# A change to a kernel

A Trainium2 kernel in raw Bass. Each change is traced through the code before it is run; then its result is given, and at the end why.

## The inputs

From the reference program:

~~~python
kernel_name = 'mk_xattn_seq_d1_seqx_r4_e9e1e8'
~~~

The reference program's inputs, by name, type and shape:

~~~text
x: float32 [4, 1024, 256]
ctx_1024: float32 [4, 77, 256]
L0_xattn_Wq: float32 [256, 256]
L0_xattn_Wkv: float32 [512, 256]
L0_xattn_Wo: float32 [256, 256]
L0_xattn_bo: float32 [256]
L0_xattn_ln_q_g: float32 [256]
L0_xattn_ln_q_b: float32 [256]
L0_xattn_ln_kv_g: float32 [256]
L0_xattn_ln_kv_b: float32 [256]
L0_xattn_W1: float32 [1024, 256]
L0_xattn_b1: float32 [1024]
L0_xattn_W2: float32 [256, 1024]
L0_xattn_b2: float32 [256]
~~~

## The kernel

This version passes the check below. Parts that the changes do not touch are left out, as marked.

~~~python
from contextlib import ExitStack
import concourse.bass as bass
from concourse import mybir
F32 = mybir.dt.float32
F32R = mybir.dt.float32r
ALU = mybir.AluOpType
ACT = mybir.ActivationFunctionType
AX = mybir.AxisListType
P = 128
B, NQ, NK, D = 4, 1024, 77, 256
H = 16
HD = D // H
DFF = 4 * D
C = 512
QT = C // P
KT = D // P
FT = DFF // P
NC = B * NQ // C
CPB = NQ // C
HPT = P // HD
NP = H // 2
QPT = P // 32
# ... lines 23 to 25 left out
EPS = 1e-5
GQ, BQ, GKV, BKV, B1 = 0, KT, 2 * KT, 3 * KT, 4 * KT
NPAR = 4 * KT + FT
# ... lines 29 to 32 left out
def first(c):
    return isinstance(c[0], int) and c == (0, 0)
def upto(c, n, k=0):
    i, u = c
    return i * (2 * n) + (n * u + k)
def build(nc, x, ctx_in, wqT, wkvT, woT, w1T, w2T, params, bo_d, b2_d, out):
    x_d = x.rearrange("b (h q p) d -> (b h) p q d", q=QT, p=P)
    out_d = out.rearrange("b (h q p) d -> (b h) p q d", q=QT, p=P)
    es = ExitStack()
    with es:
        def sb(name, shape, dt=F32):
            return es.enter_context(nc.sbuf_tensor(name, shape, dt))
        def sem(name):
            return es.enter_context(nc.semaphore(name))
        wq = [sb(f"wq_{s}", [P, KT, D], F32R) for s in ("hi", "lo")]
        wo = [sb(f"wo_{s}", [P, KT, D], F32R) for s in ("hi", "lo")]
        w1 = [sb(f"w1_{s}", [P, KT, DFF], F32R) for s in ("hi", "lo")]
        w2 = [sb(f"w2_{s}", [P, FT, D], F32R) for s in ("hi", "lo")]
        par = sb("par", [P, NPAR])
        q_bias = sb("q_bias", [P, KT])
        bo_row = sb("bo_row", [P, D])
        b2_row = sb("b2_row", [P, D])
        ident = sb("ident", [P, P])
        head_mask = sb("head_mask", [P, HPT])
        pick = sb("pick", [H, H, NK])
        neg_half = sb("neg_half", [P, QT])
        eps = sb("eps", [P, QT])
        k_split = [sb(f"k_{s}", [P, KT, B * NK], F32R) for s in ("hi", "lo")]
        k_diag = [sb(f"k_diag_{s}", [P, KT, HPT, NK], F32R) for s in ("hi", "lo")]
        k_stack = sb("k_stack", [KROWS, H, NK], F32R)
        v_all = sb("v_all", [NK, B, D])
        v_ones = sb("v_ones", [NK, H, 2, HD])
        xs = [sb(f"x_{u}", [P, QT, D]) for u in range(2)]
        stats = sb("stats", [P, QT, 6])
# ... lines 67 to 72 stand in the diff
        q_stack = sb("q_stack", [KROWS, NP, C], F32R)
        neg_max = sb("neg_max", [P, QT, H])
        neg_max_t = sb("neg_max_t", [H, C], F32R)
        probs = sb("probs", [P, PTR, 2, C])
        o_raw = sb("o_raw", [P, QT, C])
        rsum = sb("rsum", [P, QT, H])
        o_nat = xn
        x2 = [sb(f"x2_{u}", [P, QT, D]) for u in range(2)]
        x2t = [sb(f"x2t_{s}", [P, KT, C], F32R) for s in ("hi", "lo")]
        h_full = sb("h_full", [P, FT, C])
        h = [sb(f"h_{s}", [P, FT, C], F32R) for s in ("hi", "lo")]
        q_stack_v = q_stack[:, :, :].rearrange("p (t g) n -> p t g n", t=KT)
        k_stack_v = k_stack[:, :, :].rearrange("p (t g e) k -> p t g (e k)", t=KT, e=2)
        k_diag_v = [kd[:, :, :, :].rearrange("p t (g e) k -> p t g (e k)", e=2) for kd in k_diag]
        w1_raw = h_full[:, 0:4, :].rearrange("p f n -> p (f n)").rearrange("p (k n) -> p k n", k=KT)
        w2_raw = h_full[:, 4:8, :].rearrange("p f n -> p (f n)").rearrange("p (f n) -> p f n", f=FT)
        pv_flat = probs[:, :, :, :].rearrange("p a b n -> p (a b n)")
        wkv_raw = pv_flat[:, 0:1024].rearrange("p (k n) -> p k n", k=KT)
        wq_raw = pv_flat[:, 1024:1536].rearrange("p (k n) -> p k n", k=KT)
        wo_raw = pv_flat[:, 1536:2048].rearrange("p (k n) -> p k n", k=KT)
        or_flat = o_raw[:, :, :].rearrange("p a n -> p (a n)")
        ctx = or_flat[0:NK, 0:B * D].rearrange("p (b n) -> p b n", b=B)
        ctx_t = or_flat[:, B * D:B * D + KT * B * NK].rearrange("p (k n) -> p k n", k=KT)
        ps = es.enter_context(nc.psum_tensor("ps", [P, 8, 512], F32))
# ... lines 97 to 102 stand in the diff
            ident_zeroed ident_ready mask_set mask_low mask_ready pick_zeroed pick_ready pick_loaded half_set
# ... lines 104 to 110 stand in the diff
            ot_ps rsum_ready o_nat_ready at_ps o_hi_ready o_lo_ready op_ps x2_ready
            x2t_ps x2_hi_ready x2_lo_ready x2b_ready h_ps h_full_ready h_hi_ready h_lo_ready
            y_ps y_ready""".split()
        S = {n: sem(n) for n in names}
        x_loaded = [sem(f"x_loaded_{u}") for u in range(2)]
        out_stored = [sem(f"out_stored_{u}") for u in range(2)]
        block = es.enter_context(nc.Block())
        FIRST = (0, 0)
        Q_DMAS, K_DMAS = 3 * QPT + 1, 3 * QPT
# ... lines 120 to 125 stand in the diff
                down = step(c, -2) if p is None or p >= 2 else None
                nxt = step(c, 1) if p is None or p + 1 < NC else None
# ... lines 128 to 134 stand in the diff
                for u in range(2):
                    phase((i, u))
            for p in range(6, NC + 2):
                phase((p // 2, p % 2), p)
        @block.sync
        def _(sp):
# ... lines 141 to 149 stand in the diff
                if down is not None:
                    i, u = down
                    sp.wait_ge(S["y_ready"], upto(down, 2, 2))
                    sp.dma_start(out_d[i * 2 + u], x2[u][:]).then_inc(out_stored[u], 16)
            def part2(tail, front, up, new_batch):
                if front is None:
                    return
# ... lines 157 to 163 stand in the diff
                                         f32(k_diag_v[s][32 * g:32 * g + 32, :, g, :])
                                         ).then_inc(S["k_stack_loaded"], 16)
                for r, s, ready in ((0, 0, "q_hi_ready"), (2, 0, "q_hi_ready"), (1, 1, "q_lo_ready")):
                    sp.wait_ge(S[ready], upto(front, KT, KT))
                    for g in range(QPT):
                        sp.dma_start(f32(q_stack_v[32 * r:32 * r + 32, :, g, :]), f32(qt[s][32 * g:32 * g + 32, :, :])
                                     ).then_inc(S["q_stack_loaded"], 16)
                sp.wait_ge(S["mt_ready"], upto(front, 1, 1))
                sp.dma_start(f32(q_stack[96:KROWS, :, :]),
                             f32(neg_max_t[:]).unsqueeze(1).broadcast_to([H, NP, C])
                             ).then_inc(S["q_stack_loaded"], 16)
                i, u = step(front, 1)
# ... lines 176 to 181 stand in the diff
        @block.gpsimd
        def _(pool):
            pool.memset(ident[:], 0.0).then_inc(S["ident_zeroed"], 1)
            pool.memset(head_mask[:], 1.0).then_inc(S["mask_set"], 1)
            pool.memset(pick[:], 0.0).then_inc(S["pick_zeroed"], 1)
            pool.memset(neg_half[:], -0.5).then_inc(S["half_set"], 1)
            pool.memset(eps[:], EPS).then_inc(S["half_set"], 1)
            pool.memset(v_ones[:], 1.0).then_inc(S["v_set"], 1)
# ... lines 190 to 193 left out
            pool.affine_select(out=head_mask[:], in_=head_mask[:], compare_op=ALU.is_ge, fill=0.0, base=0,
                               pattern=[[-HD, HPT]], channel_multiplier=1).then_inc(S["mask_low"], 1)
            pool.wait_ge(S["mask_low"], 1)
            pool.affine_select(out=head_mask[:], in_=head_mask[:], compare_op=ALU.is_ge, fill=0.0,
                               base=HD - 1, pattern=[[HD, HPT]], channel_multiplier=-1
                               ).then_inc(S["mask_ready"], 1)
            pool.wait_ge(S["pick_zeroed"], 1)
            pool.affine_select(out=pick[:], in_=pick[:], compare_op=ALU.not_equal, fill=1.0, base=0,
# ... lines 202 to 216 stand in the diff
                                   ALU.add).then_inc(S["xbo_ready"], 1)
# ... lines 218 to 232 stand in the diff
                    pool.wait_ge(S["x2t_ps"], upto(tail, KT, KT))
                    pool.tensor_tensor(x2[u][:], x2[u][:], b2_row[:].unsqueeze(1).broadcast_to([P, QT, D]),
                                       ALU.add).then_inc(S["x2b_ready"], 1)
# ... lines 236 to 253 stand in the diff
                if first(core):
                    act.wait_ge(S["wq_lo_ready"], KT)
                    act.wait_ge(S["wo_lo_ready"], 1)
                for g in range(NP):
                    act.wait_ge(S["st_ps"], upto(core, NP, g + 1))
                    if g >= PTR:
# ... lines 260 to 265 stand in the diff
                        return
                    for f in fs:
                        if f == 0:
                            if first(up):
                                act.wait_ge(S["w1_lo_ready"], 1)
                                act.wait_ge(S["w2_lo_ready"], 1)
                            else:
                                act.wait_ge(S["h_lo_ready"], upto(step(up, -1), FT // 2, FT // 2))
# ... lines 274 to 303 stand in the diff
                        act.wait_ge(S["at_ps"], upto(tail, KT, k + 1))
                        act.activation(xt[0][:, k, :], BANK[AB[k]], ACT.Copy).then_inc(S["o_hi_ready"], 1)
                silu(3, 4, 5, 6, 7)
                if tail is not None:
                    for k in range(KT):
                        act.wait_ge(S["x2t_ps"], upto(tail, KT, k + 1))
                        act.activation(x2t[0][:, k, :], BANK[AB[k]], ACT.Copy).then_inc(S["x2_hi_ready"], 1)
            phases(act, part1, part2)
        @block.vector
        def _(dve):
            dve.wait_ge(S["ctx_loaded"], 16)
            for b in range(B):
# ... lines 316 to 326 stand in the diff
                for q in range(QT):
                    dve.bn_stats(stats[:, q, :], xs[u][:, q, :]).then_inc(S["stats_ready"], 1)
                dve.wait_ge(S["stats_ready"], upto(c, QT, QT))
            def mean_var(c):
                for q in range(QT):
                    dve.bn_aggr(mv[:, q, :], stats[:, q, :]).then_inc(S["mv_ready"], 1)
            def normalise(c):
                _, u = c
                dve.wait_ge(S["rstd_ready"], upto(c, 1, 1))
# ... lines 336 to 356 stand in the diff
                                  ).then_inc(S["wq_hi_ready"], 1)
            for k in range(KT):
                dve.wait_ge(S["wq_hi_ready"], k + 1)
# ... lines 360 to 369 stand in the diff
                t = slice(2 * g, 2 * g + 2)
# ... lines 371 to 373 left out
                dve.tensor_tensor(h[1][:, t, :], h_full[:, t, :], f32(h[0][:, t, :]), ALU.subtract
                                  ).then_inc(S["h_lo_ready"], 1)
            def save_o(c, *js):
                if c is not None:
                    for j in js:
                        dve.wait_ge(S["pv_ps"], upto(c, QT, j + 1))
                        dve.tensor_copy(o_raw[:, j, :], BANK[AB[j % 2]]).then_inc(S["o_raw_ready"], 1)
            def part1(core, down, nxt):
                if nxt is not None:
                    stats_of(nxt)
                if down is not None:
# ... lines 385 to 394 stand in the diff
                    for s in range(2):
                        dve.wait_ge(S["y_ps"], upto(down, 2, s + 1))
                        y = x2[u][:, 2 * s:2 * s + 2, :]
# ... lines 398 to 424 stand in the diff
                        o_v = BANK[AB[q % 2]].rearrange("p (h e d) -> p h e d", h=H, e=2)
                        dve.reciprocal(rsum[:, q, :], o_v[:, :, 1, 0]).then_inc(S["rsum_ready"], 1)
                        dve.wait_ge(S["rsum_ready"], upto(tail, QT, q + 1))
                        dve.tensor_tensor(o_nat[:, q, :].rearrange("p (h d) -> p h d", h=H), o_v[:, :, 0, :],
                                          rsum[:, q, :].unsqueeze(2).broadcast_to([P, H, HD]), ALU.mult
                                          ).then_inc(S["o_nat_ready"], 1)
# ... lines 431 to 448 stand in the diff
                    i, u = tail
                    if not (isinstance(i, int) and i == 0):
                        dve.wait_ge(out_stored[u], i * 16)
                    dve.wait_ge(S["xbo_ready"], upto(tail, 1, 1))
                    for s in range(2):
                        dve.wait_ge(S["op_ps"], upto(tail, 2, s + 1))
                        q = slice(2 * s, 2 * s + 2)
# ... lines 456 to 466 stand in the diff
                    for k in range(KT):
                        dve.wait_ge(S["x2_hi_ready"], upto(tail, KT, k + 1))
                        dve.tensor_tensor(x2t[1][:, k, :], BANK[AB[k]], f32(x2t[0][:, k, :]), ALU.subtract
                                          ).then_inc(S["x2_lo_ready"], 1)
            phases(dve, part1, part2)
        @block.tensor
        def _(pe):
            def turn(dst, src, n=P):
                return pe.transpose(dst, src, ident[0:n, 0:n])
            pe.wait_ge(S["ident_ready"], 1)
            for k in range(KT):
                for b in range(B):
# ... lines 479 to 505 stand in the diff
                if j == 0 and not first(core):
                    pe.wait_ge(S["x2_lo_ready"], upto(step(core, -1), KT, KT))
                if j >= 2:
                    pe.wait_ge(S["o_raw_ready"], upto(core, QT, j - 1))
                pe.wait_ge(S["exp_ready"], upto(core, NP, 2 * j + 2))
                for n in range(4):
                    last = pe.matmul(BANK[AB[j % 2]][32 * n:32 * n + 32, :],
                                     v_ones[:, 4 * j + n, :, :].rearrange("k e d -> k (e d)"),
                                     probs[0:NK, (2 * j + n // 2) % PTR, n % 2, :], start=True, stop=True,
                                     tile_position=(0, 32 * n))
                last.then_inc(S["pv_ps"], 1)
            def part1(core, down, nxt):
                def down_tile(f):
# ... lines 519 to 526 left out
                    for s in range(2):
                        for q in range(2):
                            for n, (a, w) in enumerate(SPLITS):
                                last = pe.matmul(BANK[CD[s]][:, q * D:(q + 1) * D],
# ... lines 531 to 533 left out
                        if f == FT - 1:
                            last.then_inc(S["y_ps"], 1)
                down_tile(0)
                down_tile(1)
                for g in range(NP):
                    if core is not None:
                        if g == 0:
                            pe.wait_ge(S["q_stack_loaded"], upto(core, Q_DMAS * 16, Q_DMAS * 16))
                            if first(core):
                                pe.wait_ge(S["pick_loaded"], 16)
                            if core[1] == 0:
                                pe.wait_ge(S["k_stack_loaded"], core[0] * (K_DMAS * 16) + K_DMAS * 16)
                        if g >= 2:
                            pe.wait_ge(S["exp_ready"], upto(core, NP, g - 1))
                        for e in range(2):
# ... lines 549 to 554 stand in the diff
                        values(core, (g - 3) // 2)
            def part2(tail, front, up, new_batch):
                def up_tiles(*fs):
                    if up is None:
                        return
                    for f in fs:
                        if f == 0:
                            pe.wait_ge(S["x2_lo_ready"], upto(up, KT, KT))
# ... lines 563 to 569 stand in the diff
                        for n, (w, a) in enumerate(SPLITS):
                            for k in range(KT):
                                last = pe.matmul(BANK[CD[f % 2]], w1[w][:, k, f * P:(f + 1) * P], x2t[a][:, k, :],
                                                 start=(n == 0 and k == 0), stop=(n == 2 and k == KT - 1))
                        last.then_inc(S["h_ps"], 1)
                def turn_o(*qs):
                    if tail is None:
                        return
                    for q in qs:
# ... lines 579 to 581 left out
                            pe.wait_ge(S["o_nat_ready"], upto(tail, QT, q - 1))
# ... lines 583 to 630 stand in the diff
                    for k in range(KT):
                        for q in range(QT):
# ... lines 633 to 639 stand in the diff
                    pe.wait_ge(S["o_lo_ready"], upto(tail, KT, KT))
                    for s in range(2):
                        for q in range(2):
                            m = 0
                            for a, w in SPLITS:
                                for k in range(KT):
                                    last = pe.matmul(BANK[AB[s]][:, q * D:(q + 1) * D],
                                                     xt[a][:, k, (2 * s + q) * P:(2 * s + q + 1) * P], wo[w][:, k, :],
                                                     start=(m == 0), stop=(m == 3 * KT - 1))
# ... lines 649 to 665 stand in the diff
                    for k in range(KT):
                        for q in range(QT):
                            last = turn(BANK[AB[k]][:, q * P:(q + 1) * P], x2[u][:, q, k * P:(k + 1) * P])
                        last.then_inc(S["x2t_ps"], 1)
            phases(pe, part1, part2)
# ... lines 671 to 694 left out
~~~

## The check

Each version is built for the chip and then run in the instruction-level simulator with its race detector on. The run must end, and the outputs must be finite and agree with the reference within bounds. A version can fail by a data race, a semaphore race, a deadlock, NaN or inf, wrong values, a read of memory that it has not written, or a refusal by the build. The simulator fills memory that was never written with NaN and refuses most reads of bytes that still belong to an earlier tile.

## Change 1, to the kernel above

~~~diff
--- before.py
+++ after.py
@@ -67,6 +67,8 @@
         mv = sb("mv", [P, QT, 2])
         var_eps = sb("var_eps", [P, QT])
         rstd = sb("rstd", [P, QT])
+        ctx_mv = sb("ctx_mv", [NK, B, 2])
+        ctx_rstd = sb("ctx_rstd", [NK, B])
         xn = sb("xn", [P, QT, D])
         xt = [sb(f"xt_{s}", [P, KT, C], F32R) for s in ("hi", "lo")]
         qt = [sb(f"qt_{s}", [P, KT, C], F32R) for s in ("hi", "lo")]
@@ -97,6 +99,7 @@
         PAIR = [ps[:, 0:2, :], ps[:, 2:4, :]]
         BANK = {"A": ps[:, 4, :], "B": ps[:, 5, :], "C": ps[:, 6, :], "D": ps[:, 7, :]}
         AB, CD = "AB", "CD"
+        CD_BANKS = [BANK["C"], BANK["D"]]
         TURNED = [PAIR[0][:, 0, :], PAIR[1][:, 0, :]]
         PROJ = [PAIR[0][:, 1, :], PAIR[1][:, 1, :]]
         names = """ctx_loaded wkv_loaded wq_loaded wo_loaded w1_loaded w2_loaded par_loaded rows_loaded
@@ -104,7 +107,7 @@
             v_set ctx_stats ctx_mv ctx_var ctx_rstd ctx_normed ctx_ps ctx_t_ready
             kd_ps kd_hi_ready kd_lo_ready vd_ps v_ready qb_ps qb_ready wq_hi_ready wq_lo_ready
             wo_hi_ready wo_lo_ready w1_hi_ready w1_lo_ready w2_hi_ready w2_lo_ready
-            k_diag_ready k_stack_loaded v_ones_ready
+            k_diag_hi_ready k_diag_lo_ready k_stack_loaded v_ones_ready
             stats_ready mv_ready var_ready rstd_ready xn_ready xbo_ready
             xt_ps xt_hi_ready xt_lo_ready q_ps q_hi_ready q_lo_ready q_stack_loaded
             s_ps max_ready mt_ps mt_ready st_ps exp_ready pv_ps o_raw_ready
@@ -120,6 +123,8 @@
         SPLITS = ((0, 0), (0, 1), (1, 0))
         def f32(ap):
             return ap.bitcast(F32)
+        def early(front):
+            return front is not None and isinstance(front[0], int) and front in ((0, 1), (1, 0))
         def phases(eng, part1, part2):
             def phase(c, p=None):
                 core = c if p is None or p < NC else None
@@ -128,7 +133,6 @@
                 up = step(c, -1) if p is None or 1 <= p <= NC else None
                 part1(core, down, nxt)
                 part2(core, nxt, up, c[1] == 1)
-            part2(None, FIRST, None, True)
             for p in (0, 1):
                 phase((0, p), p)
             with eng.Fori(1, 3) as i:
@@ -141,9 +145,9 @@
             sp.dma_start(ctx, ctx_in.rearrange("b k d -> k b d")).then_inc(S["ctx_loaded"], 16)
             sp.dma_start(xs[0][:], x_d[0]).then_inc(x_loaded[0], 16)
             sp.dma_start(wq_raw, wqT).then_inc(S["wq_loaded"], 16)
+            sp.dma_start(xs[1][:], x_d[1]).then_inc(x_loaded[1], 16)
             sp.dma_start(w1_raw, w1T).then_inc(S["w1_loaded"], 16)
             sp.dma_start(w2_raw, w2T).then_inc(S["w2_loaded"], 16)
-            sp.dma_start(xs[1][:], x_d[1]).then_inc(x_loaded[1], 16)
             sp.wait_ge(S["pick_ready"], 1)
             sp.dma_start(f32(k_stack[96:KROWS, :, :]), pick[:]).then_inc(S["pick_loaded"], 16)
             def part1(core, down, nxt):
@@ -157,7 +161,9 @@
                 if tail is not None:
                     sp.wait_ge(S["st_ps"], upto(tail, NP, NP))
                 if new_batch:
-                    sp.wait_ge(S["k_diag_ready"], front[0] * 4 + 4)
+                    if first(front):
+                        sp.wait_ge(S["k_diag_hi_ready"], KT)
+                    sp.wait_ge(S["k_diag_lo_ready"], front[0] * KT + KT)
                     for r, s in enumerate((0, 0, 1)):
                         for g in range(QPT):
                             sp.dma_start(f32(k_stack_v[32 * r:32 * r + 32, :, g, :]),
@@ -176,6 +182,7 @@
                 if tail is not None and not (isinstance(i, int) and i * 2 + u >= NC):
                     sp.wait_ge(S["x2_ready"], upto(tail, 2, 2))
                     sp.dma_start(xs[u][:], x_d[i * 2 + u]).then_inc(x_loaded[u], 16)
+            part2(None, FIRST, None, True)
             phases(sp, part1, part2)
             for u in range(2):
                 sp.wait_ge(out_stored[u], 16 * (NC // 2))
@@ -202,15 +209,16 @@
                                pattern=[[-1, H], [0, NK]], channel_multiplier=1).then_inc(S["pick_ready"], 1)
             pool.wait_ge(S["half_set"], 2)
             pool.wait_ge(S["ctx_mv"], B)
-            pool.tensor_scalar(var_eps[0:NK, :], mv[0:NK, :, 1], EPS, None, ALU.add).then_inc(S["ctx_var"], 1)
+            pool.tensor_scalar(var_eps[0:NK, :], ctx_mv[:, :, 1], EPS, None, ALU.add).then_inc(S["ctx_var"], 1)
             pool.wait_ge(S["ctx_var"], 1)
-            pool.tensor_tensor(rstd[0:NK, :], var_eps[0:NK, :], neg_half[0:NK, :], ALU.pow
+            pool.tensor_tensor(ctx_rstd[:], var_eps[0:NK, :], neg_half[0:NK, :], ALU.pow
                                ).then_inc(S["ctx_rstd"], 1)
             def norm(c):
                 pool.wait_ge(S["mv_ready"], upto(c, QT, QT))
                 pool.tensor_tensor(var_eps[:], mv[:, :, 1], eps[:], ALU.add).then_inc(S["var_ready"], 1)
                 pool.wait_ge(S["var_ready"], upto(c, 1, 1))
                 pool.tensor_tensor(rstd[:], var_eps[:], neg_half[:], ALU.pow).then_inc(S["rstd_ready"], 1)
+            def add_bo(c):
                 pool.wait_ge(S["xn_ready"], upto(c, QT, QT))
                 _, u = c
                 pool.tensor_tensor(xs[u][:], xs[u][:], bo_row[:].unsqueeze(1).broadcast_to([P, QT, D]),
@@ -218,15 +226,32 @@
             def lo(dst, raw, hi, ready, done):
                 pool.wait_ge(S[ready], 1)
                 pool.tensor_tensor(dst, raw, hi, ALU.subtract).then_inc(S[done], 1)
+            def spread_keys(s, b):
+                for t in range(KT):
+                    kd = f32(k_split[s][:, t, bass.ds(b * NK, NK)])
+                    pool.tensor_tensor(k_diag[s][:, t, :, :], kd.unsqueeze(1).broadcast_to([P, HPT, NK]),
+                                       head_mask[:].unsqueeze(2).broadcast_to([P, HPT, NK]), ALU.mult
+                                       ).then_inc(S[("k_diag_hi_ready", "k_diag_lo_ready")[s]], 1)
+            norm(FIRST)
+            pool.wait_ge(S["mask_ready"], 1)
+            pool.wait_ge(S["kd_lo_ready"], KT)
+            spread_keys(1, 0)
             pool.wait_ge(S["rows_loaded"], 32)
-            norm(FIRST)
             lo(wo[1][:], wo_raw, f32(wo[0][:]), "wo_hi_ready", "wo_lo_ready")
             norm((0, 1))
+            add_bo(FIRST)
             lo(w1[1][:], w1_raw, f32(w1[0][:]), "w1_hi_ready", "w1_lo_ready")
             lo(w2[1][:], w2_raw, f32(w2[0][:]), "w2_hi_ready", "w2_lo_ready")
+            add_bo((0, 1))
             def part1(core, down, nxt):
                 if nxt is not None and not (isinstance(nxt[0], int) and nxt[0] == 0):
                     norm(nxt)
+                    add_bo(nxt)
+                if nxt is not None and nxt[1] == 0:
+                    pool.wait_ge(S["s_ps"], upto(core, QT * KT, QT * KT))
+                    pool.wait_ge(S["k_stack_loaded"], nxt[0] * (K_DMAS * 16))
+                    spread_keys(0, nxt[0])
+                    spread_keys(1, nxt[0])
             def part2(tail, front, up, new_batch):
                 if tail is not None:
                     _, u = tail
@@ -236,18 +261,38 @@
             phases(pool, part1, part2)
         @block.scalar
         def _(act):
+            act.dma_start(par[:], params).then_inc(S["par_loaded"], 16)
             act.dma_start(wkv_raw, wkvT).then_inc(S["wkv_loaded"], 16)
-            act.dma_start(par[:], params).then_inc(S["par_loaded"], 16)
             act.dma_start(wo_raw, woT).then_inc(S["wo_loaded"], 16)
             act.dma_start(bo_row[:], bo_d).then_inc(S["rows_loaded"], 16)
             act.dma_start(b2_row[:], b2_d).then_inc(S["rows_loaded"], 16)
+            def place_values(b):
+                act.activation(v_ones[:, :, 0, :],
+                               v_all[:, bass.ds(b, 1), :].rearrange("k o (h d) -> k (o h) d", d=HD), ACT.Copy
+                               ).then_inc(S["v_ones_ready"], 1)
+            def turned_hi(c, banks):
+                for k in range(KT):
+                    act.wait_ge(S["xt_ps"], upto(c, KT, k + 1))
+                    act.activation(xt[0][:, k, :], banks[k], ACT.Copy).then_inc(S["xt_hi_ready"], 1)
+            def queries_hi(c, banks):
+                for t in range(KT):
+                    act.wait_ge(S["q_ps"], upto(c, KT, t + 1))
+                    act.activation(qt[0][:, t, :], banks[t], ACT.Identity, bias=q_bias[:, t:t + 1]
+                                   ).then_inc(S["q_hi_ready"], 1)
+            turned_hi(FIRST, TURNED)
+            act.wait_ge(S["qb_ready"], 1)
+            queries_hi(FIRST, PROJ)
+            act.wait_ge(S["wo_loaded"], 16)
+            act.activation(wo[0][:], wo_raw, ACT.Copy).then_inc(S["wo_hi_ready"], 1)
             for b in range(B):
                 act.wait_ge(S["vd_ps"], b + 1)
-                act.activation(v_all[:, b, :], BANK["AB"[b % 2]][0:NK, 0:D], ACT.Copy).then_inc(S["v_ready"], 1)
-            def weights_hi():
-                for w, raw, name in ((wo, wo_raw, "wo"), (w1, w1_raw, "w1"), (w2, w2_raw, "w2")):
-                    act.wait_ge(S[name + "_loaded"], 16)
-                    act.activation(w[0][:], raw, ACT.Copy).then_inc(S[name + "_hi_ready"], 1)
+                act.activation(v_all[:, b, :], BANK[AB[b % 2]][0:NK, 0:D], ACT.Copy).then_inc(S["v_ready"], 1)
+            act.wait_ge(S["v_set"], 1)
+            act.wait_ge(S["v_ready"], B)
+            place_values(0)
+            for w, raw, name in ((w1, w1_raw, "w1"), (w2, w2_raw, "w2")):
+                act.wait_ge(S[name + "_loaded"], 16)
+                act.activation(w[0][:], raw, ACT.Copy).then_inc(S[name + "_hi_ready"], 1)
             def part1(core, down, nxt):
                 if core is None:
                     return
@@ -260,6 +305,10 @@
                         act.wait_ge(S["pv_ps"], upto(core, QT, (g - PTR) // 2 + 1))
                     act.activation(probs[0:NK, g % PTR, :, :], PAIR[g % 2][0:NK], ACT.Exp, scale=SCALE
                                    ).then_inc(S["exp_ready"], 1)
+                    if early(nxt) and g == 1:
+                        turned_hi(nxt, CD_BANKS)
+                    if early(nxt) and g == 5:
+                        queries_hi(nxt, CD_BANKS)
             def part2(tail, front, up, new_batch):
                 def silu(*fs):
                     if up is None:
@@ -274,30 +323,14 @@
                         act.wait_ge(S["h_ps"], upto(up, FT, f + 1))
                         act.activation(h_full[:, f, :], BANK[CD[f % 2]], ACT.Silu,
                                        bias=par[:, B1 + f:B1 + f + 1]).then_inc(S["h_full_ready"], 1)
-                if front is not None:
-                    if new_batch:
-                        b = front[0]
-                        if tail is None:
-                            act.wait_ge(S["v_set"], 1)
-                            act.wait_ge(S["v_ready"], B)
-                        else:
-                            act.wait_ge(S["pv_ps"], upto(tail, QT, QT))
-                        act.activation(v_ones[:, :, 0, :],
-                                       v_all[:, bass.ds(b, 1), :].rearrange("k o (h d) -> k (o h) d", d=HD), ACT.Copy
-                                       ).then_inc(S["v_ones_ready"], 1)
-                    for k in range(KT):
-                        act.wait_ge(S["xt_ps"], upto(front, KT, k + 1))
-                        act.activation(xt[0][:, k, :], TURNED[k], ACT.Copy).then_inc(S["xt_hi_ready"], 1)
+                if front is not None and new_batch:
+                    act.wait_ge(S["pv_ps"], upto(tail, QT, QT))
+                    place_values(front[0])
+                if front is not None and not early(front):
+                    turned_hi(front, TURNED)
                 silu(0, 1)
-                if front is not None:
-                    if tail is None:
-                        act.wait_ge(S["qb_ready"], 1)
-                    for t in range(KT):
-                        act.wait_ge(S["q_ps"], upto(front, KT, t + 1))
-                        act.activation(qt[0][:, t, :], PROJ[t], ACT.Identity, bias=q_bias[:, t:t + 1]
-                                       ).then_inc(S["q_hi_ready"], 1)
-                if tail is None and front is not None:
-                    weights_hi()
+                if front is not None and not early(front):
+                    queries_hi(front, PROJ)
                 silu(2)
                 if tail is not None:
                     for k in range(KT):
@@ -316,11 +349,7 @@
                 dve.bn_stats(stats[0:NK, b, :], ctx[:, b, :]).then_inc(S["ctx_stats"], 1)
             for b in range(B):
                 dve.wait_ge(S["ctx_stats"], b + 1)
-                dve.bn_aggr(mv[0:NK, b, :], stats[0:NK, b, :]).then_inc(S["ctx_mv"], 1)
-            dve.wait_ge(S["ctx_rstd"], 1)
-            for b in range(B):
-                dve.tensor_scalar(ctx[:, b, :], ctx[:, b, :], mv[0:NK, b, 0:1], rstd[0:NK, b:b + 1],
-                                  ALU.subtract, ALU.mult).then_inc(S["ctx_normed"], 1)
+                dve.bn_aggr(ctx_mv[:, b, :], stats[0:NK, b, :]).then_inc(S["ctx_mv"], 1)
             def stats_of(c):
                 i, u = c
                 dve.wait_ge(x_loaded[u], i * 16 + 16)
@@ -336,21 +365,37 @@
                 for q in range(QT):
                     dve.tensor_scalar(xn[:, q, :], xs[u][:, q, :], mv[:, q, 0:1], rstd[:, q:q + 1],
                                       ALU.subtract, ALU.mult).then_inc(S["xn_ready"], 1)
+            def turned_lo(c, banks, k):
+                dve.wait_ge(S["xt_hi_ready"], upto(c, KT, k + 1))
+                dve.tensor_tensor(xt[1][:, k, :], banks[k], f32(xt[0][:, k, :]), ALU.subtract
+                                  ).then_inc(S["xt_lo_ready"], 1)
+            def queries_lo(c, banks, t):
+                dve.wait_ge(S["q_hi_ready"], upto(c, KT, t + 1))
+                dve.scalar_tensor_tensor(out=qt[1][:, t, :], in0=banks[t], scalar=q_bias[:, t:t + 1],
+                                         in1=f32(qt[0][:, t, :]), op0=ALU.add, op1=ALU.subtract
+                                         ).then_inc(S["q_lo_ready"], 1)
+            def find_max(c, q):
+                for t in range(KT):
+                    dve.wait_ge(S["s_ps"], upto(c, QT * KT, KT * q + t + 1))
+                    dve.tensor_reduce(neg_max[:, q, HPT * t:HPT * t + HPT].rearrange("p (a h) -> p a h", a=2),
+                                      PAIR[t][:, :, 0:HPT // 2 * NK].rearrange("p a (h k) -> p a h k", k=NK),
+                                      AX.X, ALU.max, negate=True).then_inc(S["max_ready"], 1)
+            def turned_max(c):
+                dve.wait_ge(S["mt_ps"], upto(c, 1, 1))
+                dve.tensor_copy(neg_max_t[:], TURNED[0][0:H, :]).then_inc(S["mt_ready"], 1)
+            dve.wait_ge(S["ctx_mv"], B)
             stats_of(FIRST)
             mean_var(FIRST)
+            dve.wait_ge(S["ctx_rstd"], 1)
+            for b in range(B):
+                dve.tensor_scalar(ctx[:, b, :], ctx[:, b, :], ctx_mv[:, b, 0:1], ctx_rstd[:, b:b + 1],
+                                  ALU.subtract, ALU.mult).then_inc(S["ctx_normed"], 1)
+            normalise(FIRST)
             dve.wait_ge(S["par_loaded"], 16)
             for k in range(KT):
                 dve.wait_ge(S["ctx_ps"], k + 1)
                 dve.tensor_scalar(ctx_t[:, k, :], BANK[AB[k]][:, 0:B * NK], par[:, GKV + k:GKV + k + 1],
                                   par[:, BKV + k:BKV + k + 1], ALU.mult, ALU.add).then_inc(S["ctx_t_ready"], 1)
-            normalise(FIRST)
-            for t in range(KT):
-                dve.wait_ge(S["kd_ps"], t + 1)
-                dve.tensor_copy(k_split[0][:, t, :], BANK[CD[t]][:, 0:B * NK]).then_inc(S["kd_hi_ready"], 1)
-            for t in range(KT):
-                dve.wait_ge(S["kd_hi_ready"], t + 1)
-                dve.tensor_tensor(k_split[1][:, t, :], BANK[CD[t]][:, 0:B * NK], f32(k_split[0][:, t, :]),
-                                  ALU.subtract).then_inc(S["kd_lo_ready"], 1)
             dve.wait_ge(S["wq_loaded"], 16)
             for k in range(KT):
                 dve.tensor_scalar(wq[0][:, k, :], wq_raw[:, k, :], par[:, GQ + k:GQ + k + 1], None, ALU.mult
@@ -360,10 +405,28 @@
                 dve.scalar_tensor_tensor(out=wq[1][:, k, :], in0=wq_raw[:, k, :], scalar=par[:, GQ + k:GQ + k + 1],
                                          in1=f32(wq[0][:, k, :]), op0=ALU.mult, op1=ALU.subtract
                                          ).then_inc(S["wq_lo_ready"], 1)
+            for k in range(KT):
+                turned_lo(FIRST, TURNED, k)
             dve.wait_ge(S["qb_ps"], 1)
-            dve.tensor_copy(q_bias[:], BANK["C"][:, 0:KT]).then_inc(S["qb_ready"], 1)
+            dve.tensor_copy(q_bias[:], BANK["A"][:, 0:KT]).then_inc(S["qb_ready"], 1)
+            for t in range(KT):
+                dve.wait_ge(S["kd_ps"], t + 1)
+                dve.tensor_copy(k_split[0][:, t, :], BANK[CD[t]][:, 0:B * NK]).then_inc(S["kd_hi_ready"], 1)
+            for t in range(KT):
+                dve.wait_ge(S["kd_hi_ready"], t + 1)
+                dve.tensor_tensor(k_split[1][:, t, :], BANK[CD[t]][:, 0:B * NK], f32(k_split[0][:, t, :]),
+                                  ALU.subtract).then_inc(S["kd_lo_ready"], 1)
             dve.wait_ge(S["mask_ready"], 1)
-            dve.wait_ge(S["kd_lo_ready"], KT)
+            for t in range(KT):
+                kd = f32(k_split[0][:, t, 0:NK])
+                dve.tensor_tensor(k_diag[0][:, t, :, :], kd.unsqueeze(1).broadcast_to([P, HPT, NK]),
+                                  head_mask[:].unsqueeze(2).broadcast_to([P, HPT, NK]), ALU.mult
+                                  ).then_inc(S["k_diag_hi_ready"], 1)
+            for t in range(KT):
+                queries_lo(FIRST, PROJ, t)
+            for q in range(QT):
+                find_max(FIRST, q)
+            turned_max(FIRST)
             def split_h(c, g):
                 if g == 0 and not first(c):
                     dve.wait_ge(S["y_ps"], upto(step(c, -1), 2, 2))
@@ -385,10 +448,17 @@
                     split_h(down, 3)
                 if nxt is not None:
                     mean_var(nxt)
+                if early(nxt):
+                    normalise(nxt)
+                    for k in range(KT):
+                        turned_lo(nxt, CD_BANKS, k)
                 save_o(core, 0)
-                if nxt is not None:
+                if nxt is not None and not early(nxt):
                     normalise(nxt)
                 save_o(core, 1)
+                if early(nxt):
+                    for t in range(KT):
+                        queries_lo(nxt, CD_BANKS, t)
                 if down is not None:
                     _, u = down
                     dve.wait_ge(S["x2b_ready"], upto(down, 1, 1))
@@ -398,27 +468,10 @@
                         dve.tensor_tensor(y, BANK[CD[s]].rearrange("p (q d) -> p q d", q=2), y, ALU.add
                                           ).then_inc(S["y_ready"], 1)
             def part2(tail, front, up, new_batch):
-                def find_max(q):
-                    for t in range(KT):
-                        dve.wait_ge(S["s_ps"], upto(front, QT * KT, KT * q + t + 1))
-                        dve.tensor_reduce(neg_max[:, q, HPT * t:HPT * t + HPT].rearrange("p (a h) -> p a h", a=2),
-                                          PAIR[t][:, :, 0:HPT // 2 * NK].rearrange("p a (h k) -> p a h k", k=NK),
-                                          AX.X, ALU.max, negate=True).then_inc(S["max_ready"], 1)
-                if front is not None:
-                    if new_batch:
-                        b = front[0]
-                        for s in range(2):
-                            for t in range(KT):
-                                kd = f32(k_split[s][:, t, bass.ds(b * NK, NK)])
-                                dve.tensor_tensor(k_diag[s][:, t, :, :], kd.unsqueeze(1).broadcast_to([P, HPT, NK]),
-                                                  head_mask[:].unsqueeze(2).broadcast_to([P, HPT, NK]), ALU.mult
-                                                  ).then_inc(S["k_diag_ready"], 1)
                 for k in range(KT):
                     save_o(tail, 2 + k)
-                    if front is not None:
-                        dve.wait_ge(S["xt_hi_ready"], upto(front, KT, k + 1))
-                        dve.tensor_tensor(xt[1][:, k, :], TURNED[k], f32(xt[0][:, k, :]), ALU.subtract
-                                          ).then_inc(S["xt_lo_ready"], 1)
+                    if front is not None and not early(front):
+                        turned_lo(front, TURNED, k)
                 if tail is not None:
                     for q in range(QT):
                         dve.wait_ge(S["ot_ps"], upto(tail, QT, q + 1))
@@ -431,18 +484,18 @@
                 if up is not None:
                     split_h(up, 0)
                 if front is not None:
-                    for t in range(KT):
-                        dve.wait_ge(S["q_hi_ready"], upto(front, KT, t + 1))
-                        dve.scalar_tensor_tensor(out=qt[1][:, t, :], in0=PROJ[t], scalar=q_bias[:, t:t + 1],
-                                                 in1=f32(qt[0][:, t, :]), op0=ALU.add, op1=ALU.subtract
-                                                 ).then_inc(S["q_lo_ready"], 1)
+                    if early(front):
+                        find_max(front, 0)
+                    else:
+                        for t in range(KT):
+                            queries_lo(front, PROJ, t)
                 if tail is not None:
                     for k in range(KT):
                         dve.wait_ge(S["o_hi_ready"], upto(tail, KT, k + 1))
                         dve.tensor_tensor(xt[1][:, k, :], BANK[AB[k]], f32(xt[0][:, k, :]), ALU.subtract
                                           ).then_inc(S["o_lo_ready"], 1)
                 if front is not None:
-                    find_max(0)
+                    find_max(front, 1 if early(front) else 0)
                 if up is not None:
                     split_h(up, 1)
                 if tail is not None:
@@ -456,11 +509,9 @@
                         dve.tensor_tensor(x2[u][:, q, :], BANK[AB[s]].rearrange("p (q d) -> p q d", q=2),
                                           xs[u][:, q, :], ALU.add).then_inc(S["x2_ready"], 1)
                 if front is not None:
-                    find_max(1)
-                    find_max(2)
-                    find_max(3)
-                    dve.wait_ge(S["mt_ps"], upto(front, 1, 1))
-                    dve.tensor_copy(neg_max_t[:], TURNED[0][0:H, :]).then_inc(S["mt_ready"], 1)
+                    for q in range(2 if early(front) else 1, QT):
+                        find_max(front, q)
+                    turned_max(front)
                 if up is not None:
                     split_h(up, 2)
                 if tail is not None:
@@ -479,27 +530,65 @@
                     pe.wait_ge(S["ctx_normed"], b + 1)
                     last = turn(BANK[AB[k]][:, b * NK:(b + 1) * NK], ctx[:, b, k * P:(k + 1) * P], NK)
                 last.then_inc(S["ctx_ps"], 1)
+            def turn_x(c, banks, k):
+                pe.wait_ge(S["xn_ready"], upto(c, QT, QT))
+                for q in range(QT):
+                    last = turn(banks[k][:, q * P:(q + 1) * P], xn[:, q, k * P:(k + 1) * P])
+                last.then_inc(S["xt_ps"], 1)
+            def project_q(c, banks):
+                pe.wait_ge(S["xt_lo_ready"], upto(c, KT, KT))
+                for t in range(KT):
+                    for n, (w, a) in enumerate(SPLITS):
+                        for k in range(KT):
+                            last = pe.matmul(banks[t], wq[w][:, k, t * P:(t + 1) * P], xt[a][:, k, :],
+                                             start=(n == 0 and k == 0), stop=(n == 2 and k == KT - 1))
+                    last.then_inc(S["q_ps"], 1)
+            def scores(c, q, new_batch):
+                for t in range(KT):
+                    if q > 0:
+                        pe.wait_ge(S["max_ready"], upto(c, QT * KT, KT * (q - 1) + t + 1))
+                    else:
+                        pe.wait_ge(S["q_lo_ready"], upto(c, KT, t + 1))
+                        if new_batch:
+                            pe.wait_ge(S["k_diag_hi_ready"], c[0] * KT + t + 1)
+                    for a in range(2):
+                        last = pe.matmul(PAIR[t][:, a, 0:HPT // 2 * NK], qt[0][:, t, q * P:(q + 1) * P],
+                                         k_diag[0][:, t, HPT // 2 * a:HPT // 2 * (a + 1), :],
+                                         start=True, stop=True)
+                    last.then_inc(S["s_ps"], 1)
+            def turn_max(c):
+                pe.wait_ge(S["max_ready"], upto(c, QT * KT, QT * KT))
+                for q in range(QT):
+                    last = turn(TURNED[0][0:H, q * P:(q + 1) * P], neg_max[:, q, :])
+                last.then_inc(S["mt_ps"], 1)
+            for k in range(KT):
+                turn_x(FIRST, TURNED, k)
             pe.wait_ge(S["ctx_t_ready"], KT)
+            pe.wait_ge(S["wq_loaded"], 16)
+            pe.wait_ge(S["par_loaded"], 16)
+            for t in range(KT):
+                for k in range(KT):
+                    last = pe.matmul(BANK["A"][:, t:t + 1], wq_raw[:, k, t * P:(t + 1) * P],
+                                     par[:, BQ + k:BQ + k + 1], start=(k == 0), stop=(k == KT - 1))
+            last.then_inc(S["qb_ps"], 1)
             pe.wait_ge(S["wkv_loaded"], 16)
             for t in range(KT):
                 for k in range(KT):
                     last = pe.matmul(BANK[CD[t]][:, 0:B * NK], wkv_raw[:, k, t * P:(t + 1) * P], ctx_t[:, k, :],
                                      start=(k == 0), stop=(k == KT - 1))
                 last.then_inc(S["kd_ps"], 1)
-            for b in range(B):
-                if b >= 2:
-                    pe.wait_ge(S["v_ready"], b - 1)
+            pe.wait_ge(S["wq_lo_ready"], KT)
+            project_q(FIRST, PROJ)
+            pe.wait_ge(S["qb_ready"], 1)
+            for q in range(QT):
+                scores(FIRST, q, True)
+                if q >= 2:
+                    pe.wait_ge(S["v_ready"], q - 1)
                 for k in range(KT):
-                    last = pe.matmul(BANK[AB[b % 2]][0:NK, 0:D], ctx_t[:, k, b * NK:(b + 1) * NK],
+                    last = pe.matmul(BANK[AB[q % 2]][0:NK, 0:D], ctx_t[:, k, q * NK:(q + 1) * NK],
                                      wkv_raw[:, k, D:2 * D], start=(k == 0), stop=(k == KT - 1))
                 last.then_inc(S["vd_ps"], 1)
-            pe.wait_ge(S["wq_loaded"], 16)
-            pe.wait_ge(S["kd_lo_ready"], KT)
-            for t in range(KT):
-                for k in range(KT):
-                    last = pe.matmul(BANK["C"][:, t:t + 1], wq_raw[:, k, t * P:(t + 1) * P],
-                                     par[:, BQ + k:BQ + k + 1], start=(k == 0), stop=(k == KT - 1))
-            last.then_inc(S["qb_ps"], 1)
+            turn_max(FIRST)
             def values(core, j):
                 if j == 0 and core[1] == 0:
                     pe.wait_ge(S["v_ones_ready"], core[0] + 1)
@@ -549,6 +638,11 @@
                             last = pe.matmul(PAIR[g % 2][0:NK, e, :], k_stack[:, 2 * g + e, :], q_stack[:, g, :],
                                              start=True, stop=True)
                         last.then_inc(S["st_ps"], 1)
+                    if early(nxt) and g == 1:
+                        for k in range(KT):
+                            turn_x(nxt, CD_BANKS, k)
+                    if early(nxt) and g == 5:
+                        project_q(nxt, CD_BANKS)
                     if g + 2 < FT:
                         down_tile(g + 2)
                     if core is not None and g % 2 == 1 and g >= 3:
@@ -563,7 +657,9 @@
                             if first(up):
                                 pe.wait_ge(S["w1_lo_ready"], 1)
                         if f < 2:
-                            if not first(up):
+                            if first(up):
+                                pe.wait_ge(S["q_lo_ready"], upto((1, 0), KT, KT))
+                            else:
                                 pe.wait_ge(S["y_ready"], upto(step(up, -1), 2, f + 1))
                         else:
                             pe.wait_ge(S["h_full_ready"], upto(up, FT, f - 1))
@@ -583,48 +679,27 @@
                         for j in range(QT):
                             last = turn(BANK[AB[q % 2]][:, j * P:(j + 1) * P], o_raw[:, j, q * P:(q + 1) * P])
                         last.then_inc(S["ot_ps"], 1)
-                def scores(q):
-                    if front is None:
-                        return
-                    for t in range(KT):
-                        if q > 0:
-                            pe.wait_ge(S["max_ready"], upto(front, QT * KT, KT * (q - 1) + t + 1))
-                        else:
-                            pe.wait_ge(S["q_lo_ready"], upto(front, KT, t + 1))
-                            if new_batch:
-                                pe.wait_ge(S["k_diag_ready"], front[0] * 4 + t + 1)
-                        for a in range(2):
-                            last = pe.matmul(PAIR[t][:, a, 0:HPT // 2 * NK], qt[0][:, t, q * P:(q + 1) * P],
-                                             k_diag[0][:, t, HPT // 2 * a:HPT // 2 * (a + 1), :],
-                                             start=True, stop=True)
-                        last.then_inc(S["s_ps"], 1)
-                def turn_x(k):
-                    if front is None:
-                        return
-                    if tail is not None:
-                        pe.wait_ge(S["exp_ready"], upto(tail, NP, NP - 1 + k))
-                    pe.wait_ge(S["xn_ready"], upto(front, QT, QT))
-                    for q in range(QT):
-                        last = turn(TURNED[k][:, q * P:(q + 1) * P], xn[:, q, k * P:(k + 1) * P])
-                    last.then_inc(S["xt_ps"], 1)
-                turn_x(0)
+                def front_scores(*qs):
+                    if front is not None:
+                        for q in qs:
+                            scores(front, q, new_batch)
+                turned = front is None or early(front)
+                if not turned:
+                    pe.wait_ge(S["exp_ready"], upto(tail, NP, NP - 1))
+                    turn_x(front, TURNED, 0)
                 if tail is not None:
                     values(tail, 3)
-                turn_x(1)
+                if not turned:
+                    pe.wait_ge(S["exp_ready"], upto(tail, NP, NP))
+                    turn_x(front, TURNED, 1)
                 up_tiles(0)
                 turn_o(0, 1)
                 up_tiles(1)
+                if turned:
+                    front_scores(0)
                 turn_o(2, 3)
-                if front is not None:
-                    if tail is None:
-                        pe.wait_ge(S["wq_lo_ready"], KT)
-                    pe.wait_ge(S["xt_lo_ready"], upto(front, KT, KT))
-                    for t in range(KT):
-                        for n, (w, a) in enumerate(SPLITS):
-                            for k in range(KT):
-                                last = pe.matmul(PROJ[t], wq[w][:, k, t * P:(t + 1) * P], xt[a][:, k, :],
-                                                 start=(n == 0 and k == 0), stop=(n == 2 and k == KT - 1))
-                        last.then_inc(S["q_ps"], 1)
+                if not turned:
+                    project_q(front, PROJ)
                 up_tiles(2)
                 if tail is not None:
                     pe.wait_ge(S["o_nat_ready"], upto(tail, QT, QT))
@@ -633,7 +708,7 @@
                             last = turn(BANK[AB[k]][:, q * P:(q + 1) * P], o_nat[:, q, k * P:(k + 1) * P])
                         last.then_inc(S["at_ps"], 1)
                 up_tiles(3)
-                scores(0)
+                front_scores(1 if turned else 0)
                 if tail is not None:
                     if first(tail):
                         pe.wait_ge(S["wo_lo_ready"], 1)
@@ -649,17 +724,15 @@
                                     m += 1
                         last.then_inc(S["op_ps"], 1)
                 up_tiles(4)
-                scores(1)
+                if not turned:
+                    front_scores(1)
                 up_tiles(5)
-                scores(2)
+                front_scores(2)
                 up_tiles(6)
-                scores(3)
+                front_scores(3)
                 up_tiles(7)
                 if front is not None:
-                    pe.wait_ge(S["max_ready"], upto(front, QT * KT, QT * KT))
-                    for q in range(QT):
-                        last = turn(TURNED[0][0:H, q * P:(q + 1) * P], neg_max[:, q, :])
-                    last.then_inc(S["mt_ps"], 1)
+                    turn_max(front)
                 if tail is not None:
                     pe.wait_ge(S["x2_ready"], upto(tail, 2, 2))
                     _, u = tail
~~~

### Trace

1. Hunks in order.
- New SBUF `ctx_mv` [77,4,2] and `ctx_rstd` [77,4]; alias `CD_BANKS`.
- `k_diag_ready` is split into hi and lo semaphores; `early(front)` is true for (0,1) and (1,0).
- `phases` loses the shared `part2(None, FIRST, None, True)`; only sync still calls it.
- Sync: the x1 load moves earlier and the k_stack waits change.
- Pool: `ctx_mv`/`ctx_rstd`, `add_bo`, `spread_keys`.
- Scalar: prologue reordered; early turn and query copies at g==1 and g==5.
- Vector: prologue reordered, `early` branches, hi `k_diag` for batch 0.
- Tensor: prologue, early `turn_x`/`project_q` into C and D, `front_scores`.

2. Name check. Semaphore `ctx_mv` lives in `S`, the tensor in a local, so they do not clash. The sbuf tensor and the semaphore share the string "ctx_mv"; `rstd`-style names were distinct before, but "stats"/"q_bias" give no precedent. Does the builder keep one namespace? The printed lines do not say; the Trainium skill does not say. New space is 32+16 bytes per partition, which is small.

3. Context statistics. Vector writes `stats[0:NK, b]`, waits `ctx_stats` b+1, writes `ctx_mv[:, b]`. Then `dve.wait_ge(S["ctx_mv"], B)` precedes `stats_of(FIRST)`, closing the overwrite of `stats`. Pool reads `ctx_mv` after `ctx_mv >= 4` into `var_eps[0:NK]`, then `ctx_rstd`. `norm(FIRST)` rewrites `var_eps[:]` after waiting only on `mv_ready`. Is the pow's read of `var_eps` finished? Both are on Pool; partitions of each core are owned by the same core, and FIFO elementwise order holds per core. In the old code `norm(FIRST)` had waited through `mv_ready`, which followed `ctx_rstd` too, since `mean_var(FIRST)` came after `ctx_normed` and hence after `ctx_rstd`. The new `mean_var(FIRST)` precedes `dve.wait_ge(S["ctx_rstd"], 1)`. So the WAR `pow` read against the `var_eps[:]` write rests on Pool order alone. The same kind of pair exists from `norm(FIRST)`'s pow to the next `norm`, though there other waits lie between (`xn_ready`). The GPSIMD page says each core starts N+1 after its share of N, and these accesses stay in the same partitions, so a same-engine write after read on the same partitions is ordered.

4. `norm((0,1))` writes `var_eps`, `rstd` after `mv_ready >= 8`. DVE issues that `mean_var` in part1 of phase 0, after `normalise(FIRST)`. Is `rstd` still being read by `normalise(FIRST)`? The `xn_ready` wait moved to `add_bo(FIRST)`, after `norm((0,1))`. The mv writes come later on DVE than `normalise(FIRST)`, with waits such as `turned_lo` between: `xt_hi_ready` needs `xt_ps`, which needs `xn_ready >= 4`. So `mv_ready` at 8 implies the reads done. For `mv[:, :, 1]` Pool's read of the first values: `rstd_ready` was waited on by DVE in `normalise(FIRST)`. Closed by `dve.wait_ge(S["rstd_ready"], upto(c, 1, 1))`.

5. `add_bo(c)` after `norm` for nxt: waits `xn_ready`, adds into `xs[u]`. Pool order: `norm((0,1))`, `add_bo(FIRST)`, lo w1, lo w2, `add_bo((0,1))`, all before `phases`. `add_bo((0,1))` needs `xn_ready` 8, given by DVE's `normalise(nxt)` in phase 0, early. lo w1 waits `w1_hi_ready`, from ScalarE's prologue. No cycle: ScalarE's prologue needs `vd_ps`, `v_set`, loads only.

6. `spread_keys(1,0)` waits `mask_ready` and `kd_lo_ready >= 2`, and writes `k_diag[1]`. It runs before `norm((0,1))`. DVE's `kd_lo` needs PE `kd_ps`, needing `ctx_t` and `wkv_loaded`. Sync then waits hi 2, lo 2 for batch 0. Fine for increments: 2 per batch each. For nxt with u==0, `part1` waits `s_ps >= upto(core, 8, 8)`, so the hi reads of the current batch's last scores are complete. For p=1, core (0,1): `upto` = 16; `s_ps` of (0,1) is produced in part2 of phase 0. Is that before? PE phase 0 part2 issues `front_scores`, so yes. `k_stack_loaded >= nxt[0]*K_DMAS*16`: batch 0's DMAs, then `spread_keys(0,1)`. Sync for the new batch waits lo `front[0]*2+2` = 4; hi for later batches is implied because Pool emits hi before lo. But does Pool in-order issue imply hi finished? Each core starts its lo share only after its hi share, and lo's semaphore joins all eight cores, so hi is complete on all cores by then. A race detector treating one engine's completions as in order agrees; `xs`-style uses exist.

7. PE `scores` for the new batch waits `k_diag_hi_ready >= c[0]*KT + t + 1`. For batch 0 the increments come from DVE (2), for later ones from Pool. Two engines increment one semaphore: is Pool's increment to 3 ordered after PE's wait at 1 or 2? Pool waited `s_ps` 16, which follows the PE waits. Sync's `wait_ge(k_diag_hi_ready, KT)` at batch 0: Pool waited `k_stack_loaded >= K_DMAS*16`, sync issues those after its wait. Ordered.

8. PE prologue banks. `turn(BANK[AB[k]])` writes ctx to A and B; `turn_x(FIRST)` writes bank 0 and bank 2 (`TURNED`). PE waits `ctx_t_ready >= 2`, so bank A is free for the bias into `BANK["A"]`. kd goes to C and D. `project_q(FIRST, PROJ)` writes banks 1 and 3. `vd` writes A at q=0 after `pe.wait_ge(S["qb_ready"], 1)`, B free. `scores(FIRST,0)` overwrites `PAIR[t]` both banks: `q_lo_ready >= t+1` for t; bank 0's `xt` reads: `project_q` waited `xt_lo_ready` 2, whose DVE reads follow ScalarE's. Closed. ScalarE `queries_hi` reads PROJ; `q_lo` follows `q_hi`. 

9. Deadlock over the prologue: PE q=2 waits `v_ready >= 1`; ScalarE does `turned_hi`, qb, `queries_hi`, `wo_loaded`, copy wo, then v. DVE: ..., wq, `turned_lo`, `qb_ps`, kd, mask, hi `k_diag`, `queries_lo`, `find_max`. `turn_max` waits `max_ready` 8, then DVE copies. DVE `turned_lo` precedes `qb_ps`, while PE emits `turn_x` first, then needs `ctx_t_ready` (DVE earlier). DVE's `ctx_ps` comes after `normalise(FIRST)`, whose `rstd_ready` comes from Pool's `norm(FIRST)`, ahead of `mask_ready`. Before that Pool needs `ctx_mv`, half set. No cycle.

10. `wq_raw`, `wo_raw`, `wkv_raw` live in `probs`; the first exp writes `probs[0:NK, 0]`. ScalarE waits `wq_lo_ready`, `wo_lo_ready`. The PE reads of `wq_raw` (qb_ps) and `wkv_raw` (`vd_ps`): ScalarE waited `qb_ready` and `vd_ps` 4. `ctx_t` and `ctx` lie in `o_raw`; `save_o` waits `pv_ps`, later than the PE reads. `v_ones` after `v_set`, `v_ready` 4 closes.

11. `h_full` aliases w1_raw/w2_raw; silu f==0 first waits `w1_lo_ready`, `w2_lo_ready`. Unchanged. `wo` lo on Pool sits after `spread_keys(1,0)`. Closed.

12. Early path, phase 0: core (0,0), nxt (0,1). PE at g==1 does `turn_x(nxt, CD_BANKS, k)` with `xn_ready` 8. C and D last held kd, read by DVE; PE's wait on `kd_lo_ready`? In PE the removed line was `pe.wait_ge(S["kd_lo_ready"], KT)`. Now `q_lo_ready` (waited in `scores`) follows kd_lo on DVE in order, so `xn_ready` 8 implies it. DVE `normalise(nxt)` overwrites `xn`, read by PE's FIRST turns: implied by `xt_hi_ready`. DVE waits `mean_var`, needing `x_loaded[1]`. `xt` overwrite by ScalarE at `turned_hi(nxt)`: PE's `project_q(FIRST)` reads of xt are before the new `xt_ps` on PE, in order. `turned_lo` into `xt[1]` follows that.

13. `project_q` at g==5 writes C, D after `xt_lo_ready` 4: DVE has read them. ScalarE `queries_hi` overwrites `qt[0]`; the old `qt` readers are the scores on PE (earlier), sync's DMAs to `q_stack` and Vector's `queries_lo`, covered by `q_lo_ready`. ScalarE's exp waited `st_ps`, and PE's g=0 waited `q_stack_loaded` Q_DMAS*16. Closed. `neg_max_t` likewise: `mt_ready` for the front comes after; its DMA was included in that wait.

14. DVE order in part1: `stats_of`, `mean_var`, `normalise`, `turned_lo`, `save_o(0)`, `save_o(1)`, `queries_lo`. PE order: g=3 `values(core,0)`, g=5: `project_q` then `values(core,1)`; g=7 values 2 waits `o_raw_ready` 1. DVE `save_o(1)` needs `pv_ps` 2, at PE g=5. ScalarE at g=5: exp 5, then `queries_hi` awaits `q_ps` at PE g=5, which needs only `xt_lo`. PE `values(core,1)` needs `exp_ready` 4. Acyclic.

15. Phase 1: core (0,1), nxt (1,0), up (0,0) in part2, down None. C and D in phase 0 part2: `up` is None, so unused until phase 1. Phase 1 part1 at g==1 overwrites C and D, which held phase 0 queries; DVE `queries_lo` precedes the scores' `q_lo_ready` 4 waited in part2. In phase 1 part2, `up_tiles(0)` first waits `q_lo_ready >= upto((1,0),2,2)` = 6: (0,0)→2, (0,1)→4, (1,0)→6. Closed. But `xn` in phase 1: `o_nat = xn`. `normalise((1,0))` writes `xn` in part1 of phase 1, after phase 0 part2 wrote `o_nat` for (0,0), read by PE turns. DVE waited `at_ps` through `o_hi_ready`, `o_lo`. Good. `xt` also reused by `xt[0]` for o: in phase 0 part2 o_hi overwrites `xt` after `at_ps`, following `project_q` on PE. And `turned_hi((1,0))` in phase 1 overwrites `xt` after `op_ps` reads, PE in order ahead of `xt_ps`.

16. Early part2: `front_scores(0)` overwrites `PAIR[t]` with `turned` true, where the removed waits were `exp_ready >= upto(tail, NP, NP-1+k)`. PAIR[0] was read by exp g=6, PAIR[1] by g=7. Is anything left? `values(tail, 3)` waits `exp_ready >= upto(core, NP, 2*3+2)` = 8. Closed. `find_max` overwrites `neg_max`; the older PE `turn_max` completed by `mt_ps`, waited on in `turned_max`. `front_scores(0)` sits before `turn_o(2,3)`, DVE's `find_max(front,0)` sits after rsum/`o_nat` for all four, needing `ot_ps` 4. `front_scores(0)` waits only `q_lo_ready` and `k_diag_hi`. For (1,0), `k_diag_hi_ready >= 3` comes from Pool's part1 phase 1, before its part2. Then `front_scores(1)` waits `max_ready`; DVE runs `find_max(front,0)` before `o_hi_ready` needs `at_ps`, which PE issued earlier. DVE then `o_lo`, `find_max(1)`. Acyclic.

17. First `scores` in the steady loop, p≥2: `scores(front,q)` unchanged in order. `turned` is a Python value: `early` returns False for a symbolic i. In the loop `Fori(1,3)` phase (i,0) has nxt (i,1), symbolic. If `step` gave an int tuple, `front in ((0, 1), (1, 0))` would still guard. Phase (1,0) non-early uses `turn_x(front, TURNED, 0)` with its exp waits.

18. `spread_keys` in the loop: phase (i,1) has nxt (i+1,0); `nxt[1] == 0` holds; `bass.ds(b * NK, NK)` with symbolic b on Pool is the form DVE used. In the tail, p=7 has nxt None; p=6 nxt u=1. Pool part1 `norm(nxt)`, then `add_bo(nxt)`, which now waits `xn_ready` before `spread_keys`; before, `norm` held the same wait. `normalise` follows `save_o(core,0)`, independent of Pool's later work, and x2b of the previous tail comes earlier. Pool reads of `k_split` written by DVE follow `kd_lo`; `head_mask` is Pool's own.

19. Removed ScalarE and sync ordering: `place_values` in part2 waits `pv_ps` of tail. Good. `xs[u]` reload by sync still follows `x2_ready`. Sync prologue `part2` waits `q_hi`, `q_lo`, `mt_ready`, all from prologue lines. The prologue `rows_loaded` wait precedes `add_bo`.

20. Weighing. Riskiest is the early use of banks C and D against the MLP tiles; it closes on `pe.wait_ge(S["q_lo_ready"], upto((1, 0), KT, KT))`. The remaining doubt is Pool's unwaited `var_eps` write after read, ordered within each core, and the cross-engine increments of `k_diag_hi_ready`, ordered by `s_ps` and `k_stack_loaded`. The forecast is a pass.

Verdict before the run: it passes the check (chance of passing: 77 in 100).

### Result

The version failed with a data race.

~~~text
RaceCondition: Single-core race (core 0)
WRITE(var_eps) without proper synchronization with prior op READ(var_eps) which is Pool instruction #17, but this WRITE is only synchronized with Pool instructions through #16.
Prior Instruction I-316 :  PL TensorTensor wait:S[ctx_var]>=1 out=[dt.float32@ctx_rstd_set:[[4, 77], [1, 4]]] in=[dt.float32@var_eps_set:[[4, 77], [1, 4]], dt.float32@neg_half_set:[[4, 77], [1, 4]]] op=AluOpType.pow  update:S[ctx_rstd]++1
Current Instruction I-318 :  PL TensorTensor wait:S[mv_ready]>=4 out=[dt.float32@var_eps_set:[[4, 128], [1, 4]]] in=[dt.float32@mv_set+1:[[8, 128], [2, 4]], dt.float32@eps_set:[[4, 128], [1, 4]]] op=AluOpType.add  update:S[var_ready]++1
~~~

## Trying a fix

Step 3 found this pair and then let it rest on Pool order. I-316, Pool instruction #17, is the pow that reads `var_eps` for the context; I-318 in `norm(FIRST)` rewrites it, synchronized only through #16. The moved `mean_var(FIRST)` set it off. Pool needs a wait on `ctx_rstd`.

~~~diff
--- before.py
+++ after.py
@@ -233,4 +233,5 @@
                                        head_mask[:].unsqueeze(2).broadcast_to([P, HPT, NK]), ALU.mult
                                        ).then_inc(S[("k_diag_hi_ready", "k_diag_lo_ready")[s]], 1)
+            pool.wait_ge(S["ctx_rstd"], 1)
             norm(FIRST)
             pool.wait_ge(S["mask_ready"], 1)
~~~

The wait at 1 is met by the pow itself, issued earlier on Pool, so the rewrite of `var_eps` follows its read and no cycle arises. Later norms follow `rstd_ready` through DVE's `mv_ready`, and `add_bo` or the `xt_hi_ready` chain covers `rstd`. No space or count changes. The remaining risk is a fault hidden behind this one, chiefly in `spread_keys` or the early use of banks C and D. Chance of passing: 80 in 100.

The patched version passed the check.

The patched version passed, so the lost order around `var_eps` was the one fault the check met. It was not run on a chip. The patch cures it with a real completion wait and keeps every part of the change. It gives up the overlap of the context's pow with `norm(FIRST)` on Pool. The printed code shows no second place to mend: later norms get their order through `rstd_ready` and Vector's `mv_ready`.

## Why change 1 failed

The deciding rule comes from the message: Pool's program order does not count as synchronization, even for a write after a read. Before the change, Vector waited on `ctx_rstd` ahead of `mean_var(FIRST)`, so `mv_ready` carried the pow's completion back to Pool.

A chip would likely be unharmed. Both operands start at partition 0, so each Q7 core meets the same partitions in both, and the Trainium skill's GPSIMD page has a core start the next instruction only after finishing its share of the last. There the checker is stricter than the page. No chip run shows this.

The trace in hindsight. Step 3 saw that the path through `ctx_rstd` was lost, then closed the pair with "a same-engine write after read on the same partitions is ordered". That may hold per core, but it was assumed to satisfy the race detector. The printed code was a hint the other way: Pool waits on its own `ctx_var`, `mask_low` and `pick_zeroed`. Each of those waits guards a read after a write, so only the message settles that a write after a read alone needs one too. Step 20 listed the doubt and discounted it again.

Step 6's "A race detector treating one engine's completions as in order agrees" fits the runs: the message counts Pool work through an instruction number, and the patched version passed with sync waiting only on the lo count for later batches.

Step 3 also credits `xn_ready` for the next `norm`, but that wait moved into `add_bo`, after `norm((0, 1))`. The order of `var_eps` there comes from `rstd_ready`, waited on by Vector before its later `mv_ready`. Step 5 says the ScalarE prologue needs only `vd_ps`, `v_set` and loads; it also needs `xt_ps`, `qb_ready`, `q_ps` and `v_ready`.

To carry over. When a reorder moves a producer ahead of a cross-engine wait, check whether that wait also carried one Pool instruction's completion back to a later Pool instruction reusing its scratch; this checker does not accept Pool program order in its place.
